# A change to a kernel

A Trainium2 kernel in Tile for eight cores. Each change is traced through the code before it is run; then its result is given, and at the end why.

## The inputs

From the reference program:

~~~python
kernel_name = 'mk_metaformer_d1_conv_nhwc256_r2_9c6d52'
~~~

The reference program's inputs, by name, type and shape, before any split over the cores:

~~~text
x: bfloat16 [1, 256, 64, 128]
L0_conv_protein_pair: bfloat16 [1, 256, 256, 64]
L0_conv_compound_pair: bfloat16 [1, 64, 64, 64]
L0_conv_z_mask: bfloat16 [1, 256, 64, 1]
L0_conv_ln_w: bfloat16 [128]
L0_conv_ln_b: bfloat16 [128]
L0_conv_lnc_w: bfloat16 [64]
L0_conv_lnc_b: bfloat16 [64]
L0_conv_gate_w: bfloat16 [128, 64]
L0_conv_gate_b: bfloat16 [64]
L0_conv_lin_w: bfloat16 [128, 64]
L0_conv_lin_b: bfloat16 [64]
L0_conv_eg_w: bfloat16 [128, 128]
L0_conv_eg_b: bfloat16 [128]
L0_conv_as_w: bfloat16 [64, 128]
L0_conv_as_b: bfloat16 [128]
L0_ffn_Wr: bfloat16 [128, 8]
L0_ffn_br: bfloat16 [8]
L0_ffn_ln_g: bfloat16 [8, 128]
L0_ffn_ln_b: bfloat16 [8, 128]
L0_ffn_W1: bfloat16 [8, 128, 512]
L0_ffn_b1: bfloat16 [8, 512]
L0_ffn_W2: bfloat16 [8, 512, 128]
L0_ffn_b2: bfloat16 [8, 128]
~~~

## The kernel

This version passes the check below. Parts that the changes do not touch are left out, as marked.

~~~python
import concourse.bass as bass
import concourse.tile as tile
from concourse import mybir
from concourse.masks import make_identity
BF = mybir.dt.bfloat16
F32 = mybir.dt.float32
AF = mybir.ActivationFunctionType
OP = mybir.AluOpType
AX = mybir.AxisListType
CORES = ("core_a", "core_b", "hbm")
GROUPS = [list(range(8))]
I32 = mybir.dt.int32
C0 = 0.25
# ... lines 14 to 21 left out
def bc(ap, shape):
    return ap.to_broadcast(shape)
def kernel(tc, ins, outs):
    nc = tc.nc
    V, S, G, T, Y = nc.vector, nc.scalar, nc.gpsimd, nc.tensor, nc.sync
# ... lines 27 to 29 left out
    ins = {k: v[tuple(slice(None) for _ in v.shape)] for k, v in ins.items()}
# ... lines 31 to 37 left out
    ):
        xs = cst.tile([128, 2, 8, 128], BF, name="xs")
# ... lines 40 to 46 left out
        wr = cst.tile([128, 8], BF, name="wr")
        br = cst.tile([1, 8], BF, name="br")
        cp = cst.tile([64, 64, 8], BF, name="cp")
        vrow = cst.tile([18, 128], BF, name="vrow")
        asw = cst.tile([64, 128], BF, name="asw")
        asb = cst.tile([1, 128], BF, name="asb")
        b1 = cst.tile([1, 8, 512], BF, name="b1")
        b2d = cst.tile([128, 4, 128], BF, name="b2d")
        ident = cst.tile([128, 128], BF, name="ident")
        make_identity(nc, ident[:])
        G.dma_start(out=bcat[:, 0:64], in_=ins[p + "gate_b"].unsqueeze(0))
        G.dma_start(out=bcat[:, 64:192], in_=ins[p + "eg_b"].unsqueeze(0))
        G.dma_start(out=bcat[:, 192:256], in_=ins[p + "lin_b"].unsqueeze(0))
        G.dma_start(out=msk[:], in_=ins[p + "z_mask"][0].rearrange("(h p) j o -> p h (j o)", p=128))
        for h in range(2):
            Y.dma_start(out=xs[:, h], in_=x[h])
        S.dma_start(out=vz[0:1, :], in_=ins[p + "ln_w"].unsqueeze(0))
        S.dma_start(out=vz[1:2, :], in_=ins[p + "ln_b"].unsqueeze(0))
        S.dma_start(out=wcat[:, 0:64], in_=ins[p + "gate_w"])
        S.dma_start(out=wcat[:, 64:192], in_=ins[p + "eg_w"])
        S.dma_start(out=wcat[:, 192:256], in_=ins[p + "lin_w"])
        S.dma_start(out=wr[:], in_=ins[f + "Wr"])
# ... lines 69 to 75 left out
        for k in range(2):
            Y.dma_start(out=vrow[16:17, 64 * k:64 * k + 64], in_=ins[p + "lnc_w"].unsqueeze(0))
            Y.dma_start(out=vrow[17:18, 64 * k:64 * k + 64], in_=ins[p + "lnc_b"].unsqueeze(0))
        Y.dma_start(out=asw[:], in_=ins[p + "as_w"])
        Y.dma_start(out=asb[:], in_=ins[p + "as_b"].unsqueeze(0))
        Y.dma_start(out=br[:], in_=ins[f + "br"].unsqueeze(0))
        Y.dma_start(out=b1[:].rearrange("p e h -> p (e h)"), in_=ins[f + "b1"].rearrange("e h -> (e h)").unsqueeze(0))
        S.preload_act_table(AF.Gelu)
        orow = cst.tile([1, 2, 128], BF, name="orow")
        V.memset(orow[:, 0], 1.0 / (128 * C0))
        V.memset(orow[:, 1], 1.0)
        c0 = cst.tile([128, 1], F32, name="c0")
        V.memset(c0[:], C0)
        ones = cst.tile([128, 128], BF, name="ones")
        G.memset(ones[:], 1.0)
        mh = cst.tile([128, 16], F32, name="mh")
        G.tensor_scalar(out=mh[:], in0=msk[:].rearrange("p h j -> p (h j)"), scalar1=0.5, scalar2=0.0, op0=OP.mult, op1=OP.add)
        mhx = cst.tile([128, 16, 64], BF, name="mhx")
        G.tensor_copy(out=mhx[:], in_=bc(mh[:].unsqueeze(2), [128, 16, 64]))
        G.memset(b2d[:], 0.0)
        for t in range(4):
            o = 64 * (t % 2) + 8 * t
            Y.dma_start(out=b2d[o:o + 8, t, :], in_=ins[f + "b2"])
        tag = cst.tile([128, 8, 8], I32, name="tag")
        G.iota(tag[:], pattern=[[0, 8], [-1, 8]], base=7, channel_multiplier=0)
        it = cst.tile([128, 64], F32, name="it")
        G.iota(it[:], pattern=[[1, 64]], base=-256, channel_multiplier=0, allow_small_or_imprecise_dtypes=True)
        islot = cst.tile([128, 64, 8], BF, name="islot")
        G.tensor_copy(out=islot[:], in_=bc(it[:].unsqueeze(2), [128, 64, 8]))
        pslot = cst.tile([128, 1], F32, name="pslot")
        for k in range(2):
            G.iota(pslot[64 * k:64 * k + 64, :], pattern=[[0, 1]], base=-256, channel_multiplier=1, allow_small_or_imprecise_dtypes=True)
        tri = cst.tile([128, 128], BF, name="tri")
        G.memset(tri[:], 1.0)
        G.affine_select(out=tri[:], in_=tri[:], pattern=[[1, 128]], compare_op=OP.is_gt, fill=0.0, base=0, channel_multiplier=-1)
        cpT = cst.tile([128, 4, 2, 64], BF, name="cpT")
        G.memset(cpT[:], 0.0)
        asd = cst.tile([128, 2, 128], BF, name="asd")
        G.memset(asd[:], 0.0)
        def tp_tile():
            return ps.tile([128, 1024], BF, tag="tp", name="tp")
        def tpf_tile():
            return ps.tile([128, 512], F32, tag="tp", name="tpf")
        def mm_tile():
            return ps.tile([128, 1024], F32, tag="mm", name="mm")
        def y_tile(dt=F32):
            return ps.tile([128, 512 if dt == F32 else 1024], dt, tag="y", name="y")
        def ln_chain(s, n, nt, specs, rs, nm):
            w = nt * len(specs)
            me, mo, qe, qo = s[:, :, 1], s[:, :, 4], s[:, :, 2], s[:, :, 5]
            d = wk.tile([128, nt], F32, tag=f"d{nt}", name="d")
# ... lines 127 to 149 stand in the diff
            return mt
        st = cst.tile([128, 16, 6], F32, name="st")
        send1 = [cst.tile([128, 8, 8, 8], BF, name=f"send1_{h}") for h in range(2)]
        recv1 = [cst.tile([128, 8, 8, 8], BF, name=f"recv1_{h}") for h in range(2)]
        send2 = [cst.tile([128, 8, 8, 8], BF, name=f"send2_{h}") for h in range(2)]
        recv2 = [cst.tile([128, 8, 8, 8], BF, name=f"recv2_{h}") for h in range(2)]
        gm = cst.tile([128, 2, 8, 128], BF, name="gm")
        ppT = cst.tile([128, 8, 2, 256], BF, name="ppT")
        w1 = cst.tile([128, 8, 512], BF, name="w1")
        wz = cst.tile([128, 256], BF, name="wz")
        csb = cst.tile([128, 16], F32, name="csb")
        lgx = cst.tile([128, 2, 8, 8], F32, name="lgx")
        asbc = cst.tile([128, 128], BF, name="asbc")
        flat = lambda t: t[:].rearrange("p r a b -> p r (a b)")
        with (
            tc.collective(replica_groups=GROUPS, shared_outs=[t[:] for t in recv1 + recv2], sems=4) as cc,
            tc.manual_schedule(engines={mybir.EngineType.PE}),
        ):
            def send(k, dst, src):
                return cc.remote_dma_broadcast_einops(flat(dst), flat(src), remote_sem=cc.sems[k], rearrange="R p S f -> S p R f")
            vt = tp_tile()
            T.transpose(vt[:, 0:2], vz[:], ident[0:2, 0:2])
            vec = cst.tile([128, 2], F32, name="vecz")
            S.copy(out=vec[:], in_=vt[:, 0:2])
            sg = cst.tile([128, 2], F32, name="sgz")
            S.activation(out=sg[:, 0:1], in_=vec[:, 0:1], func=AF.Identity, scale=-1.0 / 128)
            S.activation(out=sg[:, 1:2], in_=vec[:, 1:2], func=AF.Identity, scale=1.0 / (128 * C0), bias=sg[:, 0:1])
            mz = cst.tile([128, 128], BF, name="mz")
            S.activation(out=mz[:], in_=ident[:], func=AF.Identity, scale=vec[:, 0:1], bias=sg[:, 1:2])
            rr, nms = [], []
            for h in range(2):
                for j in range(8):
# ... lines 182 to 188 stand in the diff
            for h in range(2):
                xt = y_tile(BF)
                for j in range(8):
                    T.transpose(xt[:, 128 * j:128 * j + 128], xs[:, h, j], ident[:])
                xr = wk.tile([128, 1024], BF, tag="xr", name="xr")
                S.copy(out=xr[:], in_=xt[:])
                xrs.append(xr)
            m = mm_tile()
            T.matmul(m[:, 0:256], mz[:], wcat[:], start=True, stop=False)
            T.matmul(m[:, 0:256], orow[:, 0], bcat[:], start=False, stop=True)
            S.copy(out=wz[:], in_=m[:, 0:256])
            def pair_T(c):
                pt = y_tile(BF)
                ptv = pt[:].rearrange("p (c k i) -> p c k i", c=2, k=2)
                for k in range(2):
                    for kh in range(2):
                        for ih in range(2):
                            T.transpose(ptv[:, k, kh, 128 * ih:128 * ih + 128], pp[:, ih, 128 * kh:128 * kh + 128, c + k], ident[:])
                S.copy(out=ppT[:, c], in_=ptv[:, 0])
# ... lines 208 to 210 left out
            def normalise(h):
                xh = wk.tile([128, 8, 128], BF, tag="xh", name="xh")
                for j in range(8):
                    (G if j in (2, 4, 7) else V).tensor_scalar(out=xh[:, j], in0=xs[:, h, j], scalar1=nms[h][:, j:j + 1], scalar2=rr[h][:, j:j + 1], op0=OP.add, op1=OP.mult)
                xt = tp_tile()
                xT = wk.tile([128, 1024], BF, tag="xT", name="xT")
                for j in range(8):
                    T.transpose(xt[:, 128 * j:128 * j + 128], xh[:, j], ident[:])
                S.activation(out=xT[:, 0:512], in_=xt[:, 0:512], func=AF.Identity, bias=c0[:], scale=1.0)
                V.tensor_scalar(out=xT[:, 512:1024], in0=xt[:, 512:1024], scalar1=C0, scalar2=None, op0=OP.add)
                xTs.append(xT)
            def gates_mm(h):
                ab = wk.tile([128, 8, 64], BF, tag="ab", name="ab")
                te = wk.tile([128, 8, 192], BF, tag="te", name="te")
                for q in range(2):
                    m = mm_tile()
                    mv = m[:].rearrange("p (t c) -> p t c", t=4)
                    for k in range(4):
                        j = 4 * q + k
                        T.matmul(mv[:, k], xTs[h][:, 128 * j:128 * j + 128], wz[:], start=True, stop=True)
                    js = slice(4 * q, 4 * q + 4)
                    S.activation(out=te[:, js], in_=mv[:, :, 0:192], func=AF.Tanh, scale=0.5)
                    V.scalar_tensor_tensor(out=ab[:, js], in0=te[:, js, 0:64], scalar=1.0, in1=mhx[:, 8 * h + 4 * q:8 * h + 4 * q + 4], op0=OP.add, op1=OP.mult)
                    V.tensor_tensor(out=send1[h][:, :, js, :].rearrange("p s j c -> p j s c"), in0=ab[:, js].rearrange("p j (s c) -> p j s c", s=8),
                                    in1=mv[:, :, 192:256].rearrange("p j (s c) -> p j s c", s=8), op=OP.mult)
                inc1.append(send(h, recv1[h], send1[h]))
                for j in range(8):
                    G.tensor_scalar(out=gm[:, h, j], in0=te[:, j, 64:192], scalar1=1.0, scalar2=mh[:, h * 8 + j:h * 8 + j + 1], op0=OP.add, op1=OP.mult)
# ... lines 239 to 245 left out
            ct = y_tile(BF)
            for c in range(8):
                q, k = divmod(c, 2)
                T.transpose(ct[64 * k:64 * k + 64, 64 * q:64 * q + 64], cp[:, :, c], ident[0:64, 0:64])
            for k in range(2):
                V.tensor_copy(out=cpT[64 * k:64 * k + 64, :, k, :], in_=ct[64 * k:64 * k + 64, 0:256].rearrange("p (q j) -> p q j", q=4))
            for c in range(2, 8, 2):
                pair_T(c)
            m = y_tile()
            for h in range(2):
                for j in range(8):
                    T.matmul(m[:, 64 * h + 8 * j:64 * h + 8 * j + 8], xrs[h][:, 128 * j:128 * j + 128], wr[:], start=True, stop=True)
            T.matmul(m[:, 128:136], ones[:], wr[:], start=True, stop=True)
# ... lines 259 to 264 stand in the diff
                for c in range(8):
                    q, k = divmod(c, 2)
                    T.transpose(at[64 * k:64 * k + 64, 128 * q:128 * q + 128],
                                recv1[ih][:, :, :, c].rearrange("p r j -> p (r j)"), ident[:])
                abT = wk.tile([128, 4, 128], BF, tag="abT", name="abT")
                S.copy(out=abT[:], in_=at[:, 0:512].rearrange("p (q i) -> p q i", q=4))
                bl = mm_tile()
                bv = bl[:, 0:512].rearrange("p (c j) -> p c j", c=8)
                for c in range(8):
                    for kh in range(2):
                        T.matmul(bv[:, c], ppT[:, c, kh, 128 * ih:128 * ih + 128],
                                 recv1[kh][:, :, :, c].rearrange("p r j -> p (r j)"), start=(c == 0 and kh == 0), stop=False, skip_group_check=True)
                for q in range(4):
                    T.matmul(bv[:, 2 * q:2 * q + 2], abT[:, q], cpT[:, q], start=False, stop=(q == 3), skip_group_check=True)
                src = bl[:, 0:512].rearrange("p (c r j) -> p r j c", c=8, r=8)
                V.tensor_copy(out=send2[ih][:, 0:4], in_=src[:, 0:4])
                S.copy(out=send2[ih][:, 4:8], in_=src[:, 4:8])
# ... lines 282 to 308 stand in the diff
        pw = cst.tile([128, 4, 64], BF, name="pw")
        cmax = cst.tile([128, 4], BF, name="cmax")
        fin = cst.tile([128, 16, 128], BF, name="fin")
# ... lines 312 to 425 stand in the diff
            m = mm_tile()
            for c in range(4):
                T.matmul(m[:, 256 * c:256 * c + 256], w1[:, e, 128 * c:128 * c + 128], xcs[g][:, e].rearrange("p k s -> p (k s)"), start=True, stop=True)
            ht = hb.tile([128, 4, 256], BF, tag="ht", name="ht")
            hts[g, e] = ht
            S.activation(out=ht[:], in_=m[:].rearrange("p (c t) -> p c t", c=4), func=AF.Gelu)
        def down(g, e, y):
            ht = hts.pop((g, e))
            for q in range(2):
                o = y[:, 256 * (e % 2) + 128 * q:256 * (e % 2) + 128 * q + 128]
# ... lines 436 to 457 stand in the diff
                (recv,) = cc.sems
                inc = cc.remote_dma_broadcast_einops(every[:], fv.rearrange("p j d -> p (j d)"), remote_sem=recv, repeat="R p f -> S p R f")
                cc.wait_inc(recv, inc, acquire=[every[:]])
            h, j0 = divmod(t0, 8)
            ov = out[0, 128 * h:128 * h + 128].rearrange("p (r j) d -> p r j d", r=8)
            Y.dma_start(out=ov[:, :, j0:j0 + nt, :], in_=every[:].rearrange("p r (j d) -> p r j d", j=nt))
        def fullest():
            call = wk.tile([128, 8, 2], BF, tag="call", name="call", bufs=1)
            cm = wk.tile([128, 2], BF, tag="cm", name="cm", bufs=1)
            V.tensor_reduce(out=cm[:], in_=bc(cmax[:, 0:3].unsqueeze(1), [128, 2, 3]), axis=AX.X, op=OP.max)
            with tc.collective(replica_groups=GROUPS, shared_outs=[call[:]], sems=1) as cc:
                (recv,) = cc.sems
                inc = cc.remote_dma_broadcast_einops(call[:], cm[:], remote_sem=recv, repeat="R p f -> S p R f")
                cc.wait_inc(recv, inc, acquire=[call[:]])
# ... lines 472 to 526 stand in the diff
                        y = y_tile()
                    up(g, e)
                    down(g, e, y)
                    if e % 2:
                        S.copy(out=ysb[g][:, e - 1:e + 1].rearrange("p e q d -> p (e q d)"), in_=y[:])
                combine(g, 0, 2, True)
~~~

## The check

Each version is built for the chip and then run in the instruction-level simulator with its race detector on. The run must end, and the outputs must be finite and agree with the reference within bounds. A version can fail by a data race, a semaphore race, a deadlock, NaN or inf, wrong values, a read of memory that it has not written, or a refusal by the build. The simulator fills memory that was never written with NaN and refuses most reads of bytes that still belong to an earlier tile. Tile gives a tile its slot at its first write; tiles of one tag take their slots in the order in which the code first writes them, while other ready work may be reordered; a deadlock over slots is found when the kernel is built. The race detector takes semaphore waits and drains, with what follows from them, as order. Queue order serves between TensorE's matmuls and transposes, except in the row-tile case below; on another engine it does not order a compute instruction's write after an earlier compute instruction's read, whatever the distance. It also counts as data races, when nothing orders them, two engines on one PSUM bank and 32-partition quadrant, reads included; two matmuls from different row tiles of one tiling mode into one bank and quadrant; and two Pool instructions in which different Q7 cores both read or both write the same 16 partitions, the cores being counted from each operand's start partition. A wait on an engine's compute instruction covers its earlier compute instructions. Most reads of SBUF or PSUM bytes last written under another tensor's name are refused, padding included.

## Change 1, to the kernel above

~~~diff
--- before.py
+++ after.py
@@ -127,23 +127,35 @@
             q = wk.tile([128, nt], F32, tag=f"q{nt}", name="q")
             v = wk.tile([128, w], F32, tag=f"v{w}", name="v")
             a = wk.tile([128, w], F32, tag=f"a{w}", name="a")
-            V.tensor_tensor(out=d[:], in0=me, in1=mo, op=OP.subtract)
-            V.tensor_tensor(out=q[:], in0=qe, in1=qo, op=OP.add)
+            L = []
+            TT = lambda o, i0, i1, op: L.append(lambda: V.tensor_tensor(out=o, in0=i0, in1=i1, op=op))
+            TS = lambda o, i0, s1, s2, op0, op1=OP.bypass: L.append(lambda: V.tensor_scalar(out=o, in0=i0, scalar1=s1, scalar2=s2, op0=op0, **({} if s2 is None else {"op1": op1})))
+            ST = lambda o, i0, sc, i1, op0, op1: L.append(lambda: V.scalar_tensor_tensor(out=o, in0=i0, scalar=sc, in1=i1, op0=op0, op1=op1))
+            TT(d[:], me, mo, OP.subtract)
+            TT(q[:], qe, qo, OP.add)
             for k, (mul, eps) in enumerate(specs):
                 sl = slice(nt * k, nt * k + nt)
-                V.scalar_tensor_tensor(out=v[:, sl], in0=d[:], scalar=0.25 * mul, in1=d[:], op0=OP.mult, op1=OP.mult)
-                V.tensor_scalar(out=a[:, sl], in0=q[:], scalar1=mul / n, scalar2=eps, op0=OP.mult, op1=OP.add)
-            V.tensor_tensor(out=v[:], in0=v[:], in1=a[:], op=OP.add)
-            V.tensor_scalar(out=rs.bitcast(I32), in0=v[:].bitcast(I32), scalar1=-0.5, scalar2=float(0x5F3759DF), op0=OP.mult, op1=OP.add)
+                ST(v[:, sl], d[:], 0.25 * mul, d[:], OP.mult, OP.mult)
+                TS(a[:, sl], q[:], mul / n, eps, OP.mult, OP.add)
             if nm is not None:
-                V.tensor_tensor(out=nm, in0=me, in1=mo, op=OP.add)
-                V.tensor_scalar(out=nm, in0=nm, scalar1=-0.5, scalar2=None, op0=OP.mult)
-            V.tensor_tensor(out=v[:], in0=v[:], in1=rs, op=OP.mult)
-            V.scalar_tensor_tensor(out=a[:], in0=v[:], scalar=0.5, in1=rs, op0=OP.mult, op1=OP.mult)
-            V.scalar_tensor_tensor(out=rs, in0=a[:], scalar=-1.5, in1=rs, op0=OP.add, op1=OP.mult)
-            V.scalar_tensor_tensor(out=v[:], in0=a[:], scalar=-1.5, in1=v[:], op0=OP.add, op1=OP.mult)
-            V.scalar_tensor_tensor(out=a[:], in0=v[:], scalar=0.5, in1=rs, op0=OP.mult, op1=OP.mult)
-            V.scalar_tensor_tensor(out=rs, in0=a[:], scalar=-1.5, in1=rs, op0=OP.add, op1=OP.mult)
+                TT(nm, me, mo, OP.add)
+            TT(v[:], v[:], a[:], OP.add)
+            if nm is not None:
+                TS(nm, nm, -0.5, None, OP.mult)
+            TS(rs.bitcast(I32), v[:].bitcast(I32), -0.5, float(0x5F3759DF), OP.mult, OP.add)
+            TT(v[:], v[:], rs, OP.mult)
+            ST(a[:], v[:], 0.5, rs, OP.mult, OP.mult)
+            ST(rs, a[:], -1.5, rs, OP.add, OP.mult)
+            ST(v[:], a[:], -1.5, v[:], OP.add, OP.mult)
+            ST(a[:], v[:], 0.5, rs, OP.mult, OP.mult)
+            ST(rs, a[:], -1.5, rs, OP.add, OP.mult)
+            return L
+        def run(*lists):
+            lists = [list(l) for l in lists]
+            while any(lists):
+                for l in lists:
+                    if l:
+                        l.pop(0)()
         def fold_mat(eng, g, s, nm):
             mt = cst.tile([128, 128], BF, name=nm)
             eng.tensor_scalar(out=mt[:], in0=ident[:], scalar1=g, scalar2=s, op0=OP.mult, op1=OP.add)
@@ -182,7 +194,7 @@
                     V.bn_stats(out=st[:, h * 8 + j], in_=xs[:, h, j])
                 nm = wk.tile([128, 8], F32, tag="nm8", name="nm")
                 r = wk.tile([128, 8], F32, tag="r8", name="r")
-                ln_chain(st[:, h * 8:h * 8 + 8], 128, 8, [(1.0 + 1e-5, 1e-11)], r[:], nm[:])
+                run(ln_chain(st[:, h * 8:h * 8 + 8], 128, 8, [(1.0 + 1e-5, 1e-11)], r[:], nm[:]))
                 rr.append(r)
                 nms.append(nm)
             xrs = []
@@ -259,6 +271,28 @@
             T.matmul(m[:, 136:144], orow[:, 1], br[:], start=True, stop=True)
             V.tensor_copy(out=lgx[:].rearrange("p h j e -> p (h j e)"), in_=m[:, 0:128])
             V.tensor_copy(out=csb[:], in_=m[:, 128:144])
+            vt = y_tile(BF)
+            T.transpose(vt[:, 0:18], vrow[:], ident[0:18, 0:18])
+            vec = cst.tile([128, 18], F32, name="vece")
+            V.tensor_copy(out=vec[:], in_=vt[:, 0:18])
+            sge = cst.tile([128, 8], F32, name="sge")
+            se = cst.tile([128, 8], F32, name="se")
+            V.tensor_scalar(out=sge[:], in0=vec[:, 0:8], scalar1=-1.0 / 128, scalar2=None, op0=OP.mult)
+            V.scalar_tensor_tensor(out=se[:], in0=vec[:, 8:16], scalar=1.0 / (128 * C0), in1=sge[:], op0=OP.mult, op1=OP.add)
+            mc = cst.tile([64, 128], BF, name="mc")
+            lb = cst.tile([64, 128], BF, name="lb")
+            for k in range(2):
+                V.tensor_scalar(out=mc[:, 64 * k:64 * k + 64], in0=ident[0:64, 0:64], scalar1=-1.0 / 64, scalar2=vec[0:64, 16:17], op0=OP.add, op1=OP.mult)
+            V.tensor_scalar(out=lb[:], in0=ones[0:64, :], scalar1=vec[0:64, 17:18], scalar2=None, op0=OP.mult)
+            m = y_tile()
+            T.matmul(m[:, 0:128], mc[:], asw[:], start=True, stop=True)
+            T.matmul(m[:, 128:256], lb[:], asw[:], start=True, stop=False)
+            T.matmul(m[:, 128:256], orow[:, 1], asb[:], start=False, stop=True)
+            for k in range(2):
+                sl = slice(64 * k, 64 * k + 64)
+                S.copy(out=asd[sl, k], in_=m[sl, 0:128])
+            S.copy(out=asbc[:], in_=m[:, 128:256])
+            mes = [fold_mat(G, vec[:, e:e + 1], se[:, e:e + 1], f"me{e}") for e in range(8)]
             inc2 = []
             for ih in range(2):
                 at = tp_tile()
@@ -282,27 +316,6 @@
                 inc2.append(send(2 + ih, recv2[ih], send2[ih]))
             for ih in range(2):
                 cc.wait_inc(cc.sems[2 + ih], inc2[ih], acquire=[recv2[ih][:]])
-            vt = y_tile(BF)
-            T.transpose(vt[:, 0:18], vrow[:], ident[0:18, 0:18])
-            vec = cst.tile([128, 18], F32, name="vece")
-            V.tensor_copy(out=vec[:], in_=vt[:, 0:18])
-            sge = cst.tile([128, 8], F32, name="sge")
-            se = cst.tile([128, 8], F32, name="se")
-            V.tensor_scalar(out=sge[:], in0=vec[:, 0:8], scalar1=-1.0 / 128, scalar2=None, op0=OP.mult)
-            V.scalar_tensor_tensor(out=se[:], in0=vec[:, 8:16], scalar=1.0 / (128 * C0), in1=sge[:], op0=OP.mult, op1=OP.add)
-            mc = cst.tile([64, 128], BF, name="mc")
-            lb = cst.tile([64, 128], BF, name="lb")
-            for k in range(2):
-                V.tensor_scalar(out=mc[:, 64 * k:64 * k + 64], in0=ident[0:64, 0:64], scalar1=-1.0 / 64, scalar2=vec[0:64, 16:17], op0=OP.add, op1=OP.mult)
-            V.tensor_scalar(out=lb[:], in0=ones[0:64, :], scalar1=vec[0:64, 17:18], scalar2=None, op0=OP.mult)
-            m = y_tile()
-            T.matmul(m[:, 0:128], mc[:], asw[:], start=True, stop=True)
-            T.matmul(m[:, 128:256], lb[:], asw[:], start=True, stop=False)
-            T.matmul(m[:, 128:256], orow[:, 1], asb[:], start=False, stop=True)
-            for k in range(2):
-                sl = slice(64 * k, 64 * k + 64)
-                S.copy(out=asd[sl, k], in_=m[sl, 0:128])
-            S.copy(out=asbc[:], in_=m[:, 128:256])
         tt = cst.tile([128, 16, 128], F32, name="tt")
         xf = cst.tile([128, 16, 128], BF, name="xf")
         sel = cst.tile([128, 16, 8], BF, name="sel")
@@ -312,114 +325,128 @@
         st2 = cst.tile([128, 16, 6], F32, name="st2")
         st3 = cst.tile([128, 16, 6], F32, name="st3")
         rows = [dr.tile([64, 128], BF, name=f"rows{g}") for g in range(4)]
-        xcs, pwts = {}, {}
-        def conv_out(t0, nt, ptile):
-            h, j0 = divmod(t0, 8)
-            ts = slice(t0, t0 + nt)
-            rv = recv2[h]
-            s2, s3 = st2[:, ts], st3[:, ts]
-            early = t0 < 8
-            bl = wk.tile([128, nt, 64], BF, tag=f"bl{nt}", name="bl")
-            for k in range(0, nt, 4):
-                (S.copy if early else G.tensor_copy)(out=bl[:, k:k + 4].rearrange("p j (d c) -> p j d c", d=8), in_=rv[:, :, j0 + k:j0 + k + 4, :].rearrange("p d j c -> p j d c"))
-            for k in range(nt):
-                V.bn_stats(out=s2[:, k], in_=rv[:, :, j0 + k, :])
-            r = wk.tile([128, nt], F32, tag=f"r{nt}", name="r")
-            ln_chain(s2, 64, nt, [(1.0, 1e-5)], r[:], None)
-            cu = wk.tile([128, nt, 128], BF, tag="cu4" if nt == 4 else "xh", name="cu")
-            cv = wk.tile([128, nt, 128], BF, tag="cv4" if nt == 4 else "xr", name="cv")
-            for k0 in range(0, nt, 4):
+        xcs, pwts, mys = {}, {}, {}
+        class unit:
+            def __init__(self, t0, nt):
+                self.t0, self.nt = t0, nt
+                self.h, self.j0 = divmod(t0, 8)
+                self.s2, self.s3 = st2[:, t0:t0 + nt], st3[:, t0:t0 + nt]
+                w = lambda sh, tag, dt=F32: wk.tile([128] + sh, dt, tag=f"{tag}{nt}", name=tag)
+                self.r, self.nm, self.r2, self.nr = w([nt], "r"), w([nt], "nm"), w([2 * nt], "r2"), w([nt], "nr")
+                self.bl = w([nt, 64], "bl", BF)
+                big = lambda t4, t8: wk.tile([128, nt, 128], BF, tag=t4 if nt == 4 else t8, name=t4)
+                self.cu, self.cv, self.cT = big("cu4", "xh"), big("cv4", "xr"), big("cT4", "xT")
+                self.lg, self.l2, self.mx, self.ms = w([nt, 8], "lg"), w([nt, 8], "l2"), w([nt, 8], "mx"), w([nt], "ms")
+                self.ti = w([nt, 8], "ti", I32)
+                self.m = {}
+            def bn(self):
+                return [lambda k=k: V.bn_stats(out=self.s2[:, k], in_=recv2[self.h][:, :, self.j0 + k, :]) for k in range(self.nt)]
+            def c1(self):
+                return ln_chain(self.s2, 64, self.nt, [(1.0, 1e-5)], self.r[:], None)
+            def blc(self, k0, eng):
+                (S.copy if eng is S else eng.tensor_copy)(out=self.bl[:, k0:k0 + 4].rearrange("p j (d c) -> p j d c", d=8),
+                                                          in_=recv2[self.h][:, :, self.j0 + k0:self.j0 + k0 + 4, :].rearrange("p d j c -> p j d c"))
+            def tr(self, k0):
                 bt = tp_tile()
                 for k in range(2):
-                    T.transpose(bt[:, 128 * k:128 * k + 128], bl[:, k0 + 2 * k:k0 + 2 * k + 2].rearrange("p a b -> p (a b)"), ident[:])
-                bT = wk.tile([128, 256], BF, tag="bT", name="bT")
-                S.copy(out=bT[:], in_=bt[:, 0:256])
-                m = ptile()
+                    T.transpose(bt[:, 128 * k:128 * k + 128], self.bl[:, k0 + 2 * k:k0 + 2 * k + 2].rearrange("p a b -> p (a b)"), ident[:])
+                self.bT = wk.tile([128, 256], BF, tag="bT", name="bT")
+                S.copy(out=self.bT[:], in_=bt[:, 0:256])
+            def um(self, k0, ptile):
+                m = self.m[k0] = ptile()
                 for k in range(2):
-                    um = T.matmul(m[:, 256 * k:256 * k + 256], bT[:, 128 * k:128 * k + 128], asd[:].rearrange("p a b -> p (a b)"), start=True, stop=True)
-                for k in range(4):
-                    V.scalar_tensor_tensor(out=cu[:, k0 + k], in0=m[:, 128 * k:128 * k + 128], scalar=r[:, k0 + k:k0 + k + 1], in1=asbc[:], op0=OP.mult, op1=OP.add)
-                V.tensor_tensor(out=cv[:, k0:k0 + 4], in0=cu[:, k0:k0 + 4], in1=gm[:, h, j0 + k0:j0 + k0 + 4], op=OP.mult)
-                for k in range(k0, k0 + 4, 2):
-                    (V if early and k == 0 else G).tensor_tensor(out=tt[:, t0 + k:t0 + k + 2], in0=cv[:, k:k + 2], in1=xs[:, h, j0 + k:j0 + k + 2], op=OP.add)
-                for k in range(k0, k0 + 4):
-                    V.bn_stats(out=s3[:, k], in_=tt[:, t0 + k])
-            nm = wk.tile([128, nt], F32, tag=f"nm{nt}", name="nm")
-            r2 = wk.tile([128, 2 * nt], F32, tag=f"r2{nt}", name="r2")
-            ln_chain(s3, 128, nt, [(1.0 + 1e-5, 1e-10), (1.0, 1e-5)], r2[:], nm[:])
-            for k in range(nt):
-                (V if k % 4 == 0 or early and k % 2 == 0 else G).tensor_scalar(out=xf[:, t0 + k], in0=tt[:, t0 + k], scalar1=nm[:, k:k + 1], scalar2=r2[:, k:k + 1], op0=OP.add, op1=OP.mult)
-            cT = wk.tile([128, nt, 128], BF, tag="cT4" if nt == 4 else "xT", name="cT")
-            for k0 in range(0, nt, 4):
+                    T.matmul(m[:, 256 * k:256 * k + 256], self.bT[:, 128 * k:128 * k + 128], asd[:].rearrange("p a b -> p (a b)"), start=True, stop=True)
+            def cus(self, k0):
+                m = self.m[k0]
+                return [lambda k=k: V.scalar_tensor_tensor(out=self.cu[:, k0 + k], in0=m[:, 128 * k:128 * k + 128], scalar=self.r[:, k0 + k:k0 + k + 1], in1=asbc[:], op0=OP.mult, op1=OP.add)
+                        for k in range(4)]
+            def cvs(self, k0, e0, e1):
+                j = self.j0 + k0
+                V.tensor_tensor(out=self.cv[:, k0:k0 + 4], in0=self.cu[:, k0:k0 + 4], in1=gm[:, self.h, j:j + 4], op=OP.mult)
+                for k, eng in ((2, e1), (0, e0)):
+                    eng.tensor_tensor(out=tt[:, self.t0 + k0 + k:self.t0 + k0 + k + 2], in0=self.cv[:, k0 + k:k0 + k + 2], in1=xs[:, self.h, j + k:j + k + 2], op=OP.add)
+            def s3s(self, k0):
+                return [lambda k=k: V.bn_stats(out=self.s3[:, k0 + k], in_=tt[:, self.t0 + k0 + k]) for k in range(4)]
+            def c2(self):
+                sh = [128, self.nt, 8]
+                L = ln_chain(self.s3, 128, self.nt, [(1.0 + 1e-5, 1e-10), (1.0, 1e-5)], self.r2[:], self.nm[:])
+                return L[:-2] + [lambda: V.tensor_tensor(out=self.l2[:], in0=bc(self.nm[:].unsqueeze(2), sh), in1=bc(csb[:, 0:8].unsqueeze(1), sh), op=OP.mult)] + L[-2:-1] + [
+                    lambda: V.tensor_tensor(out=self.lg[:], in0=self.l2[:], in1=lgx[:, self.h, self.j0:self.j0 + self.nt], op=OP.add)] + L[-1:]
+            def ct(self, k0, eng):
                 ctp = tp_tile()
                 for k in range(4):
-                    T.transpose(ctp[:, 128 * k:128 * k + 128], cv[:, k0 + k], ident[:])
-                S.copy(out=cT[:, k0:k0 + 4], in_=ctp[:, 0:512].rearrange("p (k d) -> p k d", k=4))
-            ml = ptile()
-            for k in range(nt):
-                T.matmul(ml[:, 8 * k:8 * k + 8], cT[:, k], wr[:], start=True, stop=True)
-            sh = [128, nt, 8]
-            lg = wk.tile(sh, F32, tag=f"lg{nt}", name="lg")
-            l2 = wk.tile(sh, F32, tag=f"l2{nt}", name="l2")
-            V.tensor_tensor(out=lg[:], in0=ml[:, 0:8 * nt].rearrange("p (j e) -> p j e", j=nt), in1=lgx[:, h, j0:j0 + nt], op=OP.add)
-            V.tensor_tensor(out=l2[:], in0=bc(nm[:].unsqueeze(2), sh), in1=bc(csb[:, 0:8].unsqueeze(1), sh), op=OP.mult)
-            V.tensor_tensor(out=lg[:], in0=lg[:], in1=l2[:], op=OP.add)
-            V.tensor_tensor(out=lg[:], in0=lg[:], in1=bc(r2[:, nt:2 * nt].unsqueeze(2), sh), op=OP.mult)
-            V.tensor_tensor(out=lg[:], in0=lg[:], in1=bc(csb[:, 8:16].unsqueeze(1), sh), op=OP.add)
-            return um, lg, l2
-        def route(t0, nt, lg, l2):
-            sh = [128, nt, 8]
-            lgi = lg[:].bitcast(I32)
-            ti = wk.tile(sh, I32, tag=f"ti{nt}", name="ti")
-            V.tensor_scalar(out=ti[:], in0=lgi, scalar1=31, scalar2=7, op0=OP.arith_shift_right, op1=OP.bitwise_and)
-            V.tensor_tensor(out=ti[:], in0=ti[:], in1=tag[:, 0:nt], op=OP.bitwise_xor)
-            V.scalar_tensor_tensor(out=lgi, in0=lgi, scalar=-8, in1=ti[:], op0=OP.bitwise_and, op1=OP.bitwise_or)
-            mx = wk.tile(sh, F32, tag=f"mx{nt}", name="mx")
-            for k in range(nt):
-                V.max(out=mx[:, k], in_=lg[:, k])
-            sl = sel[:, t0:t0 + nt]
-            V.tensor_tensor(out=sl, in0=lg[:], in1=bc(mx[:, :, 1:2], sh), op=OP.is_ge)
-            mp = tpf_tile()
-            T.matmul(mp[:, 0:8 * nt], tri[:], sl.rearrange("p j e -> p (j e)"), start=True, stop=True)
-            T.matmul(mp[:, 8 * nt:16 * nt], ones[:], sl.rearrange("p j e -> p (j e)"), start=True, stop=True)
-            V.tensor_reduce(out=cmax[:, t0 // 4:t0 // 4 + 1], in_=mp[:, 8 * nt:16 * nt], axis=AX.X, op=OP.max)
-            pv = pw[:, t0 // 4:(t0 + nt) // 4, 32:64]
-            V.scalar_tensor_tensor(out=pv, in0=sl.rearrange("p (g j) e -> p g (j e)", j=4), scalar=-256.0, in1=mp[:, 0:8 * nt].rearrange("p (g x) -> p g x", x=32), op0=OP.mult, op1=OP.add)
-            ms = wk.tile([128, nt], F32, tag=f"ms{nt}", name="ms")
-            V.tensor_tensor(out=ms[:], in0=mx[:, :, 0], in1=mx[:, :, 1], op=OP.add)
-            V.scalar_tensor_tensor(out=lg[:], in0=bc(ms[:].unsqueeze(2), sh), scalar=-0.5, in1=lg[:], op0=OP.mult, op1=OP.add)
-            S.activation(out=l2[:], in_=lg[:], func=AF.Tanh)
-            V.scalar_tensor_tensor(out=pw[:, t0 // 4:(t0 + nt) // 4, 0:32], in0=l2[:].rearrange("p (g j) e -> p g (j e)", j=4), scalar=1.0, in1=sl.rearrange("p (g j) e -> p g (j e)", j=4), op0=OP.add, op1=OP.mult)
-        def dispatch(g):
-            xc = wk.tile([128, 8, 4, 64], BF, tag="xc", name="xc")
-            xcs[g] = xc
-            for k in range(4):
-                pm = wk.tile([128, 64, 8], BF, tag="pm", name="pm", bufs=4)
-                V.tensor_tensor(out=pm[:], in0=islot[:], in1=bc(pw[:, g, 32 + 8 * k:40 + 8 * k].unsqueeze(1), [128, 64, 8]), op=OP.is_equal)
-                m = tpf_tile()
-                T.matmul(m[:], xf[:, 4 * g + k], pm[:].rearrange("p s e -> p (s e)"), start=True, stop=True)
-                o, i_ = xc[:, :, k, :].rearrange("p e s -> p s e"), m[:].rearrange("p (s e) -> p s e", s=64)
-                if k % 2 == 0:
-                    S.activation(out=o, in_=i_, func=AF.Identity, bias=c0[:], scale=1.0)
-                else:
-                    V.tensor_scalar(out=o, in0=i_, scalar1=C0, scalar2=None, op0=OP.add)
+                    T.transpose(ctp[:, 128 * k:128 * k + 128], self.cv[:, k0 + k], ident[:])
+                (S.copy if eng is S else eng.tensor_copy)(out=self.cT[:, k0:k0 + 4], in_=ctp[:, 0:512].rearrange("p (k d) -> p k d", k=4))
+            def mls(self, ptile):
+                self.ml = ptile()
+                for k in range(self.nt):
+                    T.matmul(self.ml[:, 8 * k:8 * k + 8], self.cT[:, k], wr[:], start=True, stop=True)
+            def nrs(self):
+                V.tensor_tensor(out=self.nr[:], in0=self.nm[:], in1=self.r2[:, 0:self.nt], op=OP.mult)
+            def xfs(self, engs):
+                for k, eng in enumerate(engs):
+                    o, i_ = xf[:, self.t0 + k], tt[:, self.t0 + k]
+                    if eng is S:
+                        S.activation(out=o, in_=i_, func=AF.Identity, scale=self.r2[:, k:k + 1], bias=self.nr[:, k:k + 1])
+                    else:
+                        eng.tensor_scalar(out=o, in0=i_, scalar1=self.nm[:, k:k + 1], scalar2=self.r2[:, k:k + 1], op0=OP.add, op1=OP.mult)
+            def lgs(self):
+                nt, lg, sh = self.nt, self.lg, [128, self.nt, 8]
+                return [lambda: V.tensor_tensor(out=lg[:], in0=self.ml[:, 0:8 * nt].rearrange("p (j e) -> p j e", j=nt), in1=lg[:], op=OP.add),
+                        lambda: V.tensor_tensor(out=lg[:], in0=lg[:], in1=bc(self.r2[:, nt:2 * nt].unsqueeze(2), sh), op=OP.mult),
+                        lambda: V.tensor_tensor(out=lg[:], in0=lg[:], in1=bc(csb[:, 8:16].unsqueeze(1), sh), op=OP.add)]
+            def top(self):
+                nt, lg, ti, mx, sh = self.nt, self.lg, self.ti, self.mx, [128, self.nt, 8]
+                lgi = lg[:].bitcast(I32)
+                self.sl = sel[:, self.t0:self.t0 + nt]
+                return [lambda: V.tensor_scalar(out=ti[:], in0=lgi, scalar1=31, scalar2=7, op0=OP.arith_shift_right, op1=OP.bitwise_and),
+                        lambda: V.tensor_tensor(out=ti[:], in0=ti[:], in1=tag[:, 0:nt], op=OP.bitwise_xor),
+                        lambda: V.scalar_tensor_tensor(out=lgi, in0=lgi, scalar=-8, in1=ti[:], op0=OP.bitwise_and, op1=OP.bitwise_or)] + [
+                        lambda k=k: V.max(out=mx[:, k], in_=lg[:, k]) for k in range(nt)] + [
+                        lambda: V.tensor_tensor(out=self.sl, in0=lg[:], in1=bc(mx[:, :, 1:2], sh), op=OP.is_ge)]
+            def slots(self):
+                nt, sl, g0, g1 = self.nt, self.sl, self.t0 // 4, (self.t0 + self.nt) // 4
+                mp = tpf_tile()
+                T.matmul(mp[:, 0:8 * nt], tri[:], sl.rearrange("p j e -> p (j e)"), start=True, stop=True)
+                T.matmul(mp[:, 8 * nt:16 * nt], ones[:], sl.rearrange("p j e -> p (j e)"), start=True, stop=True)
+                V.scalar_tensor_tensor(out=pw[:, g0:g1, 32:64], in0=sl.rearrange("p (g j) e -> p g (j e)", j=4), scalar=-256.0, in1=mp[:, 0:8 * nt].rearrange("p (g x) -> p g x", x=32), op0=OP.mult, op1=OP.add)
+                return [lambda: V.tensor_reduce(out=cmax[:, g0:g0 + 1], in_=mp[:, 8 * nt:16 * nt], axis=AX.X, op=OP.max)]
+            def weights(self):
+                nt, sl, g0, g1, sh = self.nt, self.sl, self.t0 // 4, (self.t0 + self.nt) // 4, [128, self.nt, 8]
+                V.tensor_tensor(out=self.ms[:], in0=self.mx[:, :, 0], in1=self.mx[:, :, 1], op=OP.add)
+                V.scalar_tensor_tensor(out=self.lg[:], in0=bc(self.ms[:].unsqueeze(2), sh), scalar=-0.5, in1=self.lg[:], op0=OP.mult, op1=OP.add)
+                S.activation(out=self.l2[:], in_=self.lg[:], func=AF.Tanh)
+                return [lambda: V.scalar_tensor_tensor(out=pw[:, g0:g1, 0:32], in0=self.l2[:].rearrange("p (g j) e -> p g (j e)", j=4), scalar=1.0, in1=sl.rearrange("p (g j) e -> p g (j e)", j=4), op0=OP.add, op1=OP.mult)]
+        def onehots(g):
+            xcs[g] = wk.tile([128, 8, 4, 64], BF, tag="xc", name="xc")
+            pms = [wk.tile([128, 64, 8], BF, tag="pm", name="pm", bufs=4) for k in range(4)]
+            return [lambda k=k: V.tensor_tensor(out=pms[k][:], in0=islot[:], in1=bc(pw[:, g, 32 + 8 * k:40 + 8 * k].unsqueeze(1), [128, 64, 8]), op=OP.is_equal) for k in range(4)], pms
+        def gather(g, pms, k):
+            m = tpf_tile()
+            T.matmul(m[:], xf[:, 4 * g + k], pms[k][:].rearrange("p s e -> p (s e)"), start=True, stop=True)
+            o, i_ = xcs[g][:, :, k, :].rearrange("p e s -> p s e"), m[:].rearrange("p (s e) -> p s e", s=64)
+            if k % 2 == 0:
+                S.activation(out=o, in_=i_, func=AF.Identity, bias=c0[:], scale=1.0)
+            else:
+                V.tensor_scalar(out=o, in0=i_, scalar1=C0, scalar2=None, op0=OP.add)
         def back(g):
             wt = tp_tile()
             for k in range(2):
                 T.transpose(wt[64 * k:64 * k + 64, 0:128], pw[:, g], ident[:])
             wgT = wk.tile([128, 128], BF, tag="wgT", name="wgT")
-            S.copy(out=wgT[:], in_=wt[:, 0:128])
+            V.tensor_copy(out=wgT[:], in_=wt[:, 0:128])
             Y.dma_start(out=rows[g][:], in_=wgT[0:64])
             pb = wk.tile([128, 4, 1024], BF, tag="pb", name="pb", bufs=1)
             rv_ = rows[g][:].rearrange("(w q r e) t -> r w q e t", w=2, q=2, r=2)
             for k in range(2):
                 Y.dma_start(out=pb[64 * k:64 * k + 64], in_=bc(rv_[k].rearrange("w q e t -> (w q) (e t)").unsqueeze(0), [64, 4, 1024]))
-            pwt = wk.tile([128, 2, 8, 128], BF, tag="pwt", name="pwt")
-            pwts[g] = pwt, wgT
+            pwts[g] = wk.tile([128, 2, 8, 128], BF, tag="pwt", name="pwt"), wgT, pb
+        def ways(g, engs):
+            pwt, _, pb = pwts[g]
             pv = pwt[:].rearrange("p q e t -> p q (e t)")
-            V.tensor_scalar(out=pv, in0=pb[:, 2:4], scalar1=pslot[:], scalar2=None, op0=OP.is_equal)
             for k in range(2):
-                V.tensor_tensor(out=pv[:, k], in0=pv[:, k], in1=pb[:, k], op=OP.mult)
+                V.tensor_scalar(out=pv[:, k], in0=pb[:, 2 + k], scalar1=pslot[:], scalar2=None, op0=OP.is_equal)
+                engs[k].tensor_tensor(out=pv[:, k], in0=pv[:, k], in1=pb[:, k], op=OP.mult)
         steps = [(g, e) for g in range(4) for e in range(8)]
         hts, ysb = {}, {}
         def up(g, e):
@@ -436,22 +463,27 @@
                 for c in range(4):
                     T.matmul(o, ht[:, c, 128 * q:128 * q + 128], w2[:, e, c], start=(c == 0), stop=(c == 3))
         def combine(g, q0, nq, again):
-            m = mm_tile()
-            pwt, wgT = pwts[g]
-            for q in range(nq):
-                for r in range(2):
-                    o = m[:, 512 * r + 128 * q:512 * r + 128 * q + 128]
-                    sl = slice(64 * r, 64 * r + 64)
-                    if not again:
-                        T.matmul(o, wgT[sl], b2d[sl, 2 * (q0 + q) + r], start=True, stop=False)
-                    for e in range(8):
-                        T.matmul(o, pwt[sl, q0 + q, e], ysb[g][sl, e, q0 + q], start=(again and e == 0), stop=(e == 7))
+            combine_mm(g, q0, nq, range(8), again)
+            deliver(g, q0, nq, again)
+        def combine_mm(g, q0, nq, es, again=False):
+            pwt, wgT, _ = pwts[g]
+            if es[0] == 0:
+                mys[g, q0] = [tpf_tile() for r in range(2)]
+            for e in es:
+                for q in range(nq):
+                    for r in range(2):
+                        o = mys[g, q0][r][:, 128 * q:128 * q + 128]
+                        sl = slice(64 * r, 64 * r + 64)
+                        if e == 0 and not again:
+                            T.matmul(o, wgT[sl], b2d[sl, 2 * (q0 + q) + r], start=(q == 0), stop=False, skip_group_check=True)
+                        T.matmul(o, pwt[sl, q0 + q, e], ysb[g][sl, e, q0 + q], start=(again and e == 0 and q == 0), stop=(e == 7), skip_group_check=True)
+        def deliver(g, q0, nq, again=False):
             nt = 2 * nq
             t0 = 4 * g + 2 * q0
             fv = fin[:, t0:t0 + nt]
             base = fv if again else tt[:, t0:t0 + nt]
             for r in range(2):
-                V.scalar_tensor_tensor(out=fv.rearrange("p (q r) d -> p r q d", r=2)[:, r], in0=m[:, 512 * r:512 * r + 128 * nq].rearrange("p (q d) -> p q d", q=nq), scalar=0.5,
+                V.scalar_tensor_tensor(out=fv.rearrange("p (q r) d -> p r q d", r=2)[:, r], in0=mys[g, 0][r][:, 128 * q0:128 * q0 + 128 * nq].rearrange("p (q d) -> p q d", q=nq), scalar=0.5,
                                        in1=base.rearrange("p (q r) d -> p r q d", r=2)[:, r], op0=OP.mult, op1=OP.add)
             every = wk.tile([128, 8, 128 * nt], BF, tag=f"every{nt}", name="every")
             with tc.collective(replica_groups=GROUPS, shared_outs=[every[:]], sems=1) as cc:
@@ -472,55 +504,157 @@
             big = wk.tile([128, 1], I32, tag="big", name="big", bufs=1)
             V.tensor_reduce(out=big[:], in_=call[:].rearrange("p r f -> p (r f)"), axis=AX.X, op=OP.max)
             return big
-        um0, *l0 = conv_out(0, 4, tpf_tile)
-        _, *l1 = conv_out(4, 4, mm_tile)
-        route(0, 4, *l0)
-        dispatch(0)
-        mes = [fold_mat(G, vec[:, e:e + 1], se[:, e:e + 1], f"me{e}") for e in range(8)]
         def fold_w1(e):
             m = y_tile()
             T.matmul(m[:], mes[e][:], w1r[:, e], start=True, stop=False)
             T.matmul(m[:], orow[:, 0], b1[:, e], start=False, stop=True)
             S.copy(out=w1[:, e].rearrange("p (c k) -> p k c", c=4), in_=m[:].rearrange("p (k c) -> p k c", c=4))
-        with tc.issue_after(um0.ins):
-            for e in range(8):
+        E = mybir.EngineType
+        with tc.manual_schedule(engines={E.PE, E.DVE, E.Activation, E.Pool, E.SP}):
+            u0, u1, u2 = unit(0, 4), unit(4, 4), unit(8, 8)
+            for e in range(4):
                 fold_w1(e)
-        route(4, 4, *l1)
-        dispatch(1)
-        with tc.manual_schedule(engines={mybir.EngineType.SP}):
+            u0.blc(0, S)
+            u0.tr(0)
+            u0.um(0, mm_tile)
+            u1.blc(0, S)
+            u1.tr(0)
+            u1.um(0, mm_tile)
+            for e in range(4, 6):
+                fold_w1(e)
+            run(u0.bn())
+            run(u0.c1(), u1.bn())
+            run(u0.cus(0))
+            u0.cvs(0, V, G)
+            u0.ct(0, S)
+            u0.mls(mm_tile)
+            for e in range(6, 8):
+                fold_w1(e)
+            run(u0.s3s(0))
+            run(u0.c2(), u1.c1())
+            u0.nrs()
+            u0.xfs([S] * 4)
+            run(u0.lgs())
+            run(u0.top(), u1.cus(0))
+            cm = u0.slots()
+            oh, pm = onehots(0)
+            run(oh)
+            u1.cvs(0, G, G)
+            for k in range(4):
+                gather(0, pm, k)
+            u1.ct(0, V)
+            run(cm)
+            pl = u0.weights()
+            run(u1.s3s(0))
+            run(pl)
+            state = {}
+            def extra(n):
+                if n == 0:
+                    run(u1.c2(), u2.bn())
+                    u1.mls(tpf_tile)
+                    run(u1.lgs(), u2.c1()[0:0])
+                    u1.xfs([G, V, G, G])
+                    u2.blc(0, G)
+                    u2.blc(4, G)
+                    run(u1.top(), u2.c1())
+                elif n == 1:
+                    cm = u1.slots()
+                    pl = u1.weights()
+                    run(cm + pl)
+                    oh, state[1] = onehots(1)
+                    run(oh)
+                    back(0)
+                elif n == 2:
+                    for k in range(4):
+                        gather(1, state[1], k)
+                    u2.tr(0)
+                elif n == 3:
+                    u2.um(0, tpf_tile)
+                    run(u2.cus(0))
+                    u2.tr(4)
+                elif n == 4:
+                    u2.cvs(0, G, G)
+                    u2.um(4, tpf_tile)
+                    run(u2.cus(4))
+                elif n == 5:
+                    u2.cvs(4, G, G)
+                    u2.ct(0, V)
+                    run(u2.s3s(0))
+                elif n == 6:
+                    u2.ct(4, V)
+                    run(u2.s3s(4))
+                    ways(0, (V, V))
+                    back(1)
+                elif n == 7:
+                    u2.mls(tpf_tile)
+                    run(u2.c2())
+                    run(u2.lgs())
+                elif n == 8:
+                    u2.xfs([V, G] * 4)
+                    run(u2.top())
+                elif n == 9:
+                    cm = u2.slots()
+                    pl = u2.weights()
+                    run(cm + pl)
+                    oh, state[2] = onehots(2)
+                    run(oh)
+                elif n == 10:
+                    for k in range(4):
+                        gather(2, state[2], k)
+                    state["big"] = fullest()
+                elif n == 11:
+                    ways(1, (V, G))
+                    back(2)
+                elif n == 15:
+                    oh, state[3] = onehots(3)
+                    run(oh)
+                elif n == 16:
+                    for k in range(4):
+                        gather(3, state[3], k)
+                elif n == 17:
+                    ways(2, (V, G))
+                elif n == 18:
+                    back(3)
+                elif n == 22:
+                    ways(3, (V, V))
+                elif n in (27, 29, 31):
+                    combine_mm(3, 0, 2, range(n - 27, n - 25))
             up(*steps[0])
             for n, (g, e) in enumerate(steps):
                 if e == 0:
                     ysb[g] = wk.tile([128, 8, 2, 128], BF, tag="ysb", name="ysb")
-                if (g, e) == (0, 1):
-                    back(0)
-                    _, *l2 = conv_out(8, 8, tpf_tile)
-                if (g, e) == (0, 5):
-                    route(8, 8, *l2)
-                if (g, e) in ((0, 6), (1, 6), (2, 2)):
-                    back(g + 1)
-                if (g, e) in ((1, 2), (2, 1)):
-                    dispatch(g + 1)
+                if n + 1 < len(steps):
+                    up(*steps[n + 1])
+                extra(n)
                 if e % 2 == 0:
                     y = y_tile()
-                if n + 1 < len(steps):
-                    up(*steps[n + 1])
                 down(g, e, y)
                 if e % 2:
-                    S.copy(out=ysb[g][:, e - 1:e + 1].rearrange("p e q d -> p (e q d)"), in_=y[:])
-                if e == 0 and g > 0:
+                    ev = ysb[g][:, e - 1:e + 1].rearrange("p e q d -> p (e q d)")
+                    if n == 31:
+                        S.copy(out=ev[:, 0:256], in_=y[:, 0:256])
+                        V.tensor_copy(out=ev[:, 256:512], in_=y[:, 256:512])
+                    elif g < 2:
+                        S.copy(out=ev, in_=y[:])
+                    else:
+                        V.tensor_copy(out=ev, in_=y[:])
+                if e == 1 and g > 0:
                     combine(g - 1, 0, 2, False)
-                if (g, e) == (1, 4):
-                    big = fullest()
-            combine(3, 0, 1, False)
-            combine(3, 1, 1, False)
+            combine_mm(3, 0, 2, range(6, 8))
+            deliver(3, 0, 1)
+            deliver(3, 1, 1)
+            big = state["big"]
         rv = nc.values_load(big[0:1, 0:1], min_val=0, max_val=128)
         with tc.If(rv > CAP):
             V.tensor_scalar(out=islot[:], in0=islot[:], scalar1=64.0, scalar2=None, op0=OP.add)
             V.tensor_scalar(out=pslot[:], in0=pslot[:], scalar1=64.0, scalar2=None, op0=OP.add)
             for g in range(4):
-                dispatch(g)
+                oh, pm = onehots(g)
+                run(oh)
+                for k in range(4):
+                    gather(g, pm, k)
                 back(g)
+                ways(g, (V, V))
                 ysb[g] = wk.tile([128, 8, 2, 128], BF, tag="ysb", name="ysb")
                 for e in range(8):
                     if e % 2 == 0:
~~~

### Trace

1. Hunks in order.
   - `ln_chain` returns a list of closures, and `run` interleaves such lists round-robin.
   - The first caller is wrapped in `run`.
   - The `vece`/`mc`/`lb`/`asd`/`asbc` block moves ahead of the send2 loop, with `mes` appended.
   - `conv_out`/`route`/`dispatch` become class `unit`, `onehots` and `gather`. `back` loses its DVE part to `ways`.
   - `combine` splits into `combine_mm` and `deliver`, on two `tp` tiles instead of one `mm` tile.
   - The main loop puts five engines under manual order, with `extra(n)`. The `If` body uses the new pieces.

2. Do the closures bind the right values? `TT`, `TS` and `ST` take operands as arguments, so `v[:, sl]` is evaluated when the entry is built. The lists elsewhere use `k=k`. The order of one list is v, a, nm sum, v+a, nm scaled, rs seed, then the iterations. No step reads a value before its producer. The seed and nm steps are merely exchanged.

3. Does `c2` splice correctly? `L[:-2]` holds both nm steps, so `l2 = nm*csb` is legal there. Then comes the penultimate step, `lg = l2 + lgx`, and the last. `lgs` gives (ml + lg)·r + csb: the old sum, associated differently in fp32. `weights` overwrites `l2` by Tanh only after that use. The formula is kept.

4. Moved block: who writes its inputs? `vrow`, `asw`, `asb`, `ident`, `ones`, `orow` and the `asd` memset all stand far above. The `y` tiles in order are logits `m` (already copied to `lgx` and `csb`), `vt` (copied to `vec`), then `m` (copied to `asd` and `asbc`), one at a time. `mes` needs `vec` and `se`, written just above. Its Pool operands are SBUF, all 128 partitions. Nothing arises here.

5. How many slots do the pools have? The pool lines are left out. `xrs` keeps two `xr` tiles alive until the logits matmuls, so `wk` gives at least two. For PSUM, `tp` and `y` tiles take one bank and `mm` two. No PSUM tile names its own `bufs`, and a uniform two fills 2+4+2 = 8 banks. The exact value is not printed, so two is an inference.

6. PSUM slots in the manual prologue, since a write whose slot is freed only by later code could deadlock.
   - `mm`: `u0.um`, `u1.um` make two live. `run(u0.cus(0))` frees the first before `u0.mls(mm_tile)`. `u0.lgs` and `u1.cus` free both before `up(*steps[0])`.
   - `tp`: `u0.slots()` leaves `mp` live until `run(cm)`. Meanwhile each `gather(0, pm, k)` takes one tile and evacuates it, then `u1.ct(0, V)` does the same. The maximum is two, and Tile allocates from a free pool, so the same free slot can serve repeatedly.
   - `y`: one per `fold_w1`.

7. `tp` in the loop.
   - n=0: `u1.ml`, read by `lgs`.
   - n=1: `mp` consumed by `run(cm + pl)`, then `wt`.
   - n=3: `u2.m[0]` is read by `cus(0)` before `tr(4)`. n=4: `m[4]` is likewise read by `cus(4)`.
   - n=7: `ml`, read by `lgs`.
   - n=9: `mp` freed, then `combine(0)` takes two and `deliver` reads them. n=17 and 25 do likewise.
   - n=27: `mys[3, 0]` takes both slots until the final delivers. No `extra` after 22 takes a `tp` tile, and `combine(2)` at 25 precedes 27.

   The count never exceeds two.

8. SBUF tags in the loop.
   - `pb` (bufs=1): back(0) n=1, ways(0) then back(1) n=6, ways(1) then back(2) n=11, ways(2) n=17, back(3) n=18, ways(3) n=22. Each read precedes the next write.
   - `wgT`: back(2) at 11 needs wgT(0), freed by combine(0) at the end of n=9. Back(3) at 18 needs wgT(1), freed at n=17.
   - `pwt`: ways(2) at 17 follows pwt(0)'s last use at 9. Ways(3) at 22 follows combine(1) at 17.
   - `ysb`: the write for g=1 at n=9 precedes `combine(0)` at n=9, so two are live, and step 5 gives two. For g=2 at n=17, ysb(0) went at 9.
   - `xc`: gather(2) at n=10 follows `up` of step 7, issued at n=6. Gather(3) at 16 follows step 15, issued at 14.
   - `pm` has four, and every onehots comes after the previous gather.

9. Are values ready before use? `up` of step 8 is issued at n=7 and gather(1) at n=2; step 16 at n=15 against n=10; step 24 at n=23 against n=16. `u2.bn` runs at n=0 before its `c1`, and `cus` comes at n=3. `fullest` at n=10 reads `cmax[:, 0:3]`, and u2 writes column 2 at n=9. `combine_mm(3)` at 27, 29 and 31 reads e 0–1, 2–3 and 4–5, copied at 25, 27 and 29. e 6–7 follow after the loop.

10. Accumulation in `combine_mm`. For r, bank `mys[..][r]`: e=0, q=0 has `start`, clearing the bank's bits. Does q=1's first matmul, with start False, add stale data? Its columns 128–255 have clear bits, and the Trainium skill's PSUM page says such a matmul overwrites. No second start follows in the bank. With `again`, only e=0 and q=0 starts. The two 64-row tiles write separate banks, so row tiles never share one. `deliver(3,1,1)` reads columns 128–255 of the same tile, as written.

11. Bank sharing. At n=31 ScalarE and VectorE read halves of one `y` bank. Tile serialises two engines on a bank of one tensor, reads included, so that is ordered. Pool's new operands (`bl`, `cv`, `tt`, `xf`, `pv`) are SBUF and start at partition 0. ScalarE's `xfs` takes `r2` and `nr` as per-partition fp32 pointers; `nrs` writes `nr` first, and t·r + nm·r equals the old (t+nm)·r.

12. Tiles never written: `u2.c1()[0:0]` makes d8, q8, v8 and a8 tiles with no access, and `nr` of u1 and u2 is never touched. A slot comes at the first write, so these take none and nothing reads them. The Trainium skill does not say how the builder treats them.

13. Collectives under full manual order: each core sends before its own wait, in the same code order. deliver(0) at 9, `fullest` at 10, then 17, 25 and the two last. The SP stores of `every` wait only on earlier code. In `deliver` no backward dependency is printed. In the `If`, onehots, gather, back and ways run in sequence per g, and `mys` is made anew since `es[0] == 0`.

14. Weighing: no certain fault was found. The riskiest accesses are the two `tp` tiles held from n=27, closed by the absence of any `tp` writer after `combine(2)`, and q=1's unstarted group, closed by `start=(q == 0)` in the same bank. What remains is the unprinted PSUM buffer count and the unwritten tiles, a deadlock or build risk. The forecast is a pass.

Verdict before the run: it passes the check (chance of passing: 77 in 100).

### Result

The version passed the check.

## Why change 1 passed

A near version deadlocked:

~~~text
concourse.bass_interp.DeadlockException: Deadlock detected!
Tile tpf_1497 (needed by I-1500, InstMatmult from kernel.py::478) is waiting for a slot of tag 'tp' of pool 'ps' (bufs=2); all of that tag's slots are held by tp_1477, tpf_1496.
Tile wgT_1480 (needed by I-1481, InstTensorCopy from kernel.py::437) is waiting for a slot of tag 'wgT' (without tag= or offset=, a tile's tag is its name) of pool 'wk' (bufs=2); all of that tag's slots are held by wgT_1114, wgT_1348.
If the tiles on a line above must be live at the same time, raise bufs= for their tag or give some of them another tag.
[cut]
~~~

From that version to this one:

~~~diff
--- before.py
+++ after.py
@@ -614,4 +614,5 @@
                 elif n == 17:
                     ways(2, (V, G))
+                elif n == 18:
                     back(3)
                 elif n == 22:
~~~

The easiest place to break was the slot order around `back(3)`. It writes a new `wgT`, and that tag has two slots. After `back(2)` at n=11 they hold g=1 and g=2. The g=1 tile is read by `T.matmul(o, wgT[sl], b2d[sl, 2 * (q0 + q) + r], ...)` in `combine(1)`, which is called at the end of n=17, after `extra(17)`. `elif n == 18:` puts `back(3)` behind that release.

The near version lacks that line, so `back(3)` ran inside `extra(17)`. Its transposes took a `tp` slot (tp_1477, likely `wt`). The copy to wgT_1480 waited for wgT_1114 or wgT_1348. `combine_mm` for g=1 took tpf_1496, likely its r=0 bank, and its matmul I-1500 needed tpf_1497, likely the r=1 bank. The `tp` tag has two slots as well, so that matmul waited for tp_1477, which only the blocked copy could free. As the first matmul into the r=1 bank, I-1500 is itself a read of the old `wgT`, and the q=1 reads of that tile stood behind it.

The two-slot counts come from the message. That a tile keeps its slot until its last reader, with PE and DVE in written order under `manual_schedule`, follows from the code and the builder's slot rule.

On a chip. No chip run of this version is shown, and a pass in the simulator leaves that open.

The trace in hindsight. The forecast was right. Step 8 decided it: "Back(3) at 18 needs wgT(1), freed at n=17" is exactly the margin the near version lost. Step 7 counted the `tp` slots but says "No `extra` after 22 takes a `tp` tile"; false, since `extra(27)` calls `combine_mm(3, 0, 2, ...)`, which makes two `tpf_tile`s, as the same step records. The count stays at two, because later calls at 29 and 31 reuse them. Step 14 leans on the same words. Step 5's two buffers were an inference; the message confirms two for `tp` in `ps` and for `wgT` in `wk`. The pass settles for the builder the doubt over unwritten tiles in step 12.

To carry over. When a manually ordered loop allocates a tile from a two-slot tag, check that the last reader of one of the two tiles that hold its slots is written earlier in the code, not later in the same trip; count any other tag's slot that the blocked writer's input holds.
